# A change to a kernel

A Trainium2 kernel in raw Bass. Each change is traced through the code before it is run; then its result is given, and at the end why.

## The inputs

From the reference program:

~~~python
kernel_name = 'mk_recurrent_d2_jaxref_r8_4f5700'
~~~

The reference program's inputs, by name, type and shape:

~~~text
L0_attn_x: float32 [16, 256, 128]
L0_attn_Wq: float32 [128, 512]
L0_attn_Wk: float32 [128, 512]
L0_attn_Wv: float32 [128, 128]
L0_attn_Wg: float32 [128, 128]
L0_attn_Wgk1: float32 [128, 16]
L0_attn_Wgk2: float32 [16, 512]
L0_attn_bgk2: float32 [512]
L0_attn_Wo: float32 [128, 128]
L0_attn_gnw: float32 [32]
L0_ffn_Wg: float32 [8, 128]
L0_ffn_W1: float32 [8, 512, 128]
L0_ffn_b1: float32 [8, 512]
L0_ffn_Wo: float32 [128, 256]
L0_ffn_bo: float32 [128]
L1_attn_w_qkv: float32 [128, 384]
L1_attn_w_proj: float32 [128, 128]
L1_ffn_router_w: float32 [16, 128]
L1_ffn_router_bias: float32 [16]
L1_ffn_bank_mag: float32 [16, 128, 256]
L1_ffn_bank_freq: float32 [16, 128, 256]
L1_ffn_bank_phase: float32 [16, 256]
L1_ffn_bank_down: float32 [16, 256, 128]
L1_ffn_norm_w: float32 [128]
~~~

## The kernel

This version passes the check below. Parts that the changes do not touch are left out, as marked.

~~~python
import concourse.bass as bass
from concourse import mybir
from contextlib import ExitStack
F32 = mybir.dt.float32
BF16 = mybir.dt.bfloat16
I32 = mybir.dt.int32
ACT = mybir.ActivationFunctionType
ALU = mybir.AluOpType
AX = mybir.AxisListType.X
BLOCKED = "blocked"
NT = 32
NB = 16
NG = 8
E0, E1 = 8, 16
G0, G1 = 18, 20
TWO_PI = 6.2831845
INV2PI = 0.15915494309189535
MAGIC = 12582912.0
TABLES = {ACT.Exp: ("exp", "ln"), ACT.Tanh: ("exp",), ACT.Ln: ("ln",), ACT.Sin: ("sin",)}
class Tok:
    def __init__(self, sem=None, val=None, at=0.0):
        self.sem, self.val, self.at, self.used = sem, val, at, False
class Queues:
    ENG = ("pe", "act", "dve", "pool", "sp")
    def __init__(self, nc, ctx):
        self.sem = {e: ctx.enter_context(nc.semaphore(f"done_{e}")) for e in self.ENG}
        self.q = {e: [] for e in self.ENG}
        self.rings = {}
        self.two = {e: [] for e in self.ENG}
        self.clock = {e: 0.0 for e in self.ENG}
        self.latest = 0.0
        self.nc, self.ctx = nc, ctx
    def _flat(self, waits):
        ws = []
        for w in waits:
            ws += w if isinstance(w, (list, tuple)) else [w]
        for w in ws:
            w.used = True
        return ws
    def _time(self, e, ws, us, more=0.0):
        begin = max([self.clock[e]] + [w.at + 0.15 for w in ws])
        self.clock[e] = begin + us
        end = begin + us + more
        self.latest = max(self.latest, end)
        return end
    def op(self, e, f, *waits, us=0.2):
        ws = self._flat(waits)
        t = Tok(self.sem[e])
        if e != "pe":
            if len(self.two[e]) == 2:
                w = self.two[e].pop(0)
                w.used = True
                ws.append(w)
            self.two[e].append(t)
        t.at = self._time(e, ws, us, 0.1 if e == "pe" else 0.0)
        self.q[e].append((ws, f, t, 1))
        return t
    def dma(self, e, f, ring, n, *waits, us=0.6, more=2.0):
        r = self.rings.setdefault(ring, [[], 0])
        if len(r[0]) < n:
            r[0].append([self.ctx.enter_context(self.nc.semaphore(f"dma_{ring}{len(r[0])}")), None])
        slot = r[0][r[1] % n]
        r[1] += 1
        ws = self._flat(([slot[1]] if slot[1] else [],) + waits)
        t = Tok(slot[0], (slot[1].val if slot[1] else 0) + 16, self._time(e, ws, us, more))
        t.used = True
# ... lines 67 to 69 left out
    def count(self):
        for e in self.ENG:
            n = 0
            for _, _, t, inc in self.q[e]:
                if inc == 1 and t.used:
                    n += 1
                    t.val = n
    def write(self, e, eng):
        seen = {}
        for ws, f, t, inc in self.q[e]:
            need = {}
            for w in ws:
                k = id(w.sem)
                if w.val > seen.get(k, 0) and w.val > need.get(k, (None, 0))[1]:
                    need[k] = (w.sem, w.val)
            for k, (s, v) in need.items():
                eng.wait_ge(s, v)
                seen[k] = v
            if f is None:
                continue
            ins = f(eng)
            if t.used:
                ins.then_inc(t.sem, inc)
class Bank:
    def __init__(self, t):
        self.t, self.free = t, []
class Buf:
    def __init__(self, ap, free=()):
        self.ap, self.free = ap, list(free)
def build(nc, A, out):
    ctx = ExitStack()
    with ctx:
        Q = Queues(nc, ctx)
        op, dma = Q.op, Q.dma
        words = 53200
        arena = ctx.enter_context(nc.sbuf_tensor("arena", [128, words], F32))
        at = [0]
        def sb(n, dt=F32):
            w = n if dt in (F32, I32) else (n + 1) // 2
            o = at[0]
            at[0] += w
            assert at[0] <= words, at[0]
            v = arena[:, o:o + w]
            return v if dt == F32 else v.bitcast(dt)
        banks = [Bank(ctx.enter_context(nc.psum_tensor(f"bank{i}", [128, 512], F32))) for i in range(8)]
        rings = {"A1": [banks[0:2], 0], "A2": [banks[2:4], 0], "A3": [banks[4:5], 0],
                 "B1": [banks[5:7], 0], "B2": [banks[7:8], 0]}
        def take(r):
            s = rings[r]
            b = s[0][s[1] % len(s[0])]
            s[1] += 1
            return b
        def mm(o, l, r, *w, start=True, stop=True):
            us = max(64, r.free_size()) / 2400 * (4 if r.dtype == F32 else 1)
            return op("pe", lambda e: e.matmul(o, l, r, start=start, stop=stop, skip_group_check=True), *w, us=us)
        def tr(o, i, ident, *w):
            return op("pe", lambda e: e.transpose(o, i, ident), *w, us=0.055)
        table = [None]
        def act(o, i, f, *w, scale=1.0, bias=0.0):
            us = 0.08 + i.free_size() * 0.00083
            have = TABLES.get(f)
            if have and table[0] not in have:
                table[0] = have[0]
                us += 1.28
            if not isinstance(bias, float):
                us += 0.09
            if f == ACT.Copy:
                return op("act", lambda e: e.activation(o, i, f, scale=scale), *w, us=us)
            return op("act", lambda e: e.activation(o, i, f, scale=scale, bias=bias), *w, us=us)
        def cost(eng, a):
            return 0.07 + a.free_size() * (0.00104 if eng == "dve" else 0.002)
        def tt(o, a, b, f, *w, eng="dve"):
            return op(eng, lambda e: e.tensor_tensor(o, a, b, f), *w, us=cost(eng, o))
        def ts(o, a, s1, s2, f1, f2, *w, eng="dve"):
            if s2 is None:
                return op(eng, lambda e: e.tensor_scalar(o, a, s1, None, f1), *w, us=cost(eng, o))
            return op(eng, lambda e: e.tensor_scalar(o, a, s1, s2, f1, f2), *w, us=cost(eng, o))
        def stt(o, a, s, b, f1, f2, *w):
            return op("dve", lambda e: e.scalar_tensor_tensor(o, a, s, b, f1, f2), *w, us=cost("dve", o))
        def cp(o, i, *w, eng="dve"):
            return op(eng, lambda e: e.tensor_copy(o, i), *w, us=cost(eng, o))
        def red(o, i, f, *w, negate=None):
            if negate:
                return op("dve", lambda e: e.tensor_reduce(o, i, AX, f, negate=True), *w, us=cost("dve", i))
            return op("dve", lambda e: e.tensor_reduce(o, i, AX, f), *w, us=cost("dve", i))
        def power(o, i, n, *w):
            return op("pool", lambda e: e.tensor_tensor(o, i, half[:, 0:n], ALU.pow), *w, t_half, us=0.3 + 0.17 * n)
        def recip(o, i, *w):
            return op("dve", lambda e: e.reciprocal(o, i), *w, us=0.1 + 0.007 * i.free_size())
        def fill(o, v, *w):
            return op("pool", lambda e: e.memset(o, v), *w, us=cost("pool", o))
        def bc(ap, axis, shape):
            return ap.unsqueeze(axis).to_broadcast(shape)
        def load(o, i, *w, us=0.6, more=2.5):
            return dma("sp", lambda e: e.dma_start(o, i), "ld", 24, *w, us=us, more=more)
# ... lines 165 to 177 left out
        identb = sb(128, BF16)
        trib = sb(128, BF16)
        onesb = sb(128, BF16)
        negb = sb(128, BF16)
        negTb = sb(128, BF16)
# ... lines 183 to 196 left out
        nscr = Buf(sb(512))
# ... lines 198 to 221 left out
        MF = sb(16384, BF16).rearrange("p (z c) -> p z c", z=2)
        stage1 = [Buf(sb(1024)) for _ in range(2)]
        rsc1 = Buf(arena[:, at[0]:at[0] + 6144])
        DN = sb(4096)
# ... lines 226 to 230 left out
        ub = [Buf(xnf[:, 2048 + 1024 * i:3072 + 1024 * i]) for i in range(2)]
        X1 = max(X1, at[0])
        at[0] = X1
        W1 = sb(8192, BF16).rearrange("p (z c) -> p z c", z=2)
# ... lines 235 to 238 left out
        hb = [Buf(sb(1024)) for _ in range(2)]
        yb0 = [Buf(sb(512)) for _ in range(2)]
        stage0 = yb0
        Y1 = at[0]
        at[0] = X1
        bufQs = Buf(sb(1024, BF16).rearrange("p (u c) -> p u c", u=2))
        bufKs = Buf(sb(1024, BF16).rearrange("p (u c) -> p u c", u=2))
        bufQK = [Buf(sb(2048, BF16).rearrange("p (z g q) -> p z g q", z=2, g=4)) for _ in range(2)]
        bufQ2 = [Buf(sb(1024, BF16).rearrange("p (g q) -> p g q", g=4)) for _ in range(2)]
        bufVe = [Buf(sb(288).rearrange("p (t h c) -> p t h c", t=2, h=16)) for _ in range(2)]
        PT = [Buf(sb(3072)) for _ in range(2)]
        ry = Buf(sb(32))
        yt = Buf(sb(256))
        yT = Buf(sb(256))
        at[0] = max(Y1, at[0])
        xTb = [Buf(sb(1024, BF16).rearrange("p (z c) -> p z c", z=2)) for _ in range(2)]
        print("words", X0, X1, Y1, at[0])
        xs = [nc.dram_tensor(f"xs{l}", (G * 512, 128), F32).ap() for l, G in enumerate((G0, G1))]
        ys = [nc.dram_tensor(f"ys{l}", (G * 512, 128), F32).ap() for l, G in enumerate((G0, G1))]
        xd = A["x"].rearrange("(t p) d -> p t d", p=128)
        t_x = [load(x[:, 0:4, :], xd[:, 0:4, :])]
        t_cst = load(cst, A["cst"])
        t_x += [load(x[:, 4 * g:4 * g + 4, :], xd[:, 4 * g:4 * g + 4, :]) for g in range(1, NG)]
        t_gk1, t_gk2 = load(Wgk1, A["Wgk1"]), load(Wgk2[0:17, :], A["Wgk2"])
        t_wq, t_wk, t_wvg = load(Wq, A["Wq"]), load(Wk, A["Wk"]), load(Wvg, A["Wvg"])
# ... lines 264 to 273 left out
        t_trib = cp(trib, tri, t_cst)
        t_onb = cp(onesb, ones, t_cst)
        t_ngb = cp(negb, negm_c, t_cst)
        t_ngTb = cp(negTb, negmT_c, t_cst)
        def split(dst, src, st, tok0, n=1024):
            done = []
            for c in range(src.shape[1] // n):
                b = st[c % 2]
                b_ap = b.ap[:, 0:n]
                tl = load(b_ap, src[:, n * c:n * c + n], b.free, tok0)
                hi, lo = dst[:, 0, n * c:n * c + n], dst[:, 1, n * c:n * c + n]
                t1 = act(hi, b_ap, ACT.Copy, tl)
                t2 = tt(lo, b_ap, hi, ALU.subtract, t1)
                b.free = [t2]
                done.append(t2)
                yield
            return done
        tw1 = []
        def weights0():
            tw1.extend((yield from split(W1, A["W1"], stage0, [], 512)))
        zt = [[], []]
        def zeros():
            for l, G in enumerate((G0, G1)):
                v = xs[l].rearrange("(p r) d -> p (r d)", p=128)
                n = G * 512
                for o in range(0, n, 1024):
                    m = min(1024, n - o)
                    zt[l].append(dma("sp", lambda e, v=v, o=o, m=m: e.dma_start(v[:, o:o + m], zero[:, 0:m]), "zf", 20, t_zero))
                    yield
        t_wos = ts(Wo, Wo, gnw, 0.5, ALU.mult, ALU.mult, t_wo, t_gnw)
        st = [stats[:, 16 * i:16 * i + 16] for i in range(12)]
        t_n = [[None] * NG, [None] * NG]
        t_xT = [[None] * NG, [None] * NG]
        def norm(l, g, ready, free):
            k = st[g % 4]
            mu, va, rs = k[:, 0:4], k[:, 4:8], k[:, 8:12]
            xg, xo = x[:, 4 * g:4 * g + 4, :], xn[:, 4 * g:4 * g + 4, :]
            sq = nscr.ap.rearrange("p (t d) -> p t d", t=4)
            t = red(mu, xg, ALU.add, ready)
            t = ts(mu, mu, 1.0 / 128, None, ALU.mult, None, t)
            t = tt(xo, xg, bc(mu, 2, [128, 4, 128]), ALU.subtract, t, free)
            yield
            t = act(sq, xo, ACT.Square, t, nscr.free)
            t = red(va, sq, ALU.add, t)
            nscr.free = [t]
            t = ts(va, va, 1.0 / 128, 1e-5, ALU.mult, ALU.add, t)
# ... lines 320 to 332 left out
        def route(l, E, rs_):
            R = rs_.ap
            free = rs_.free
            o = [0]
            def s(n, dt=F32):
                w = n if dt == F32 else (n + 1) // 2
                v = R[:, o[0]:o[0] + w]
                o[0] += w
                return v if dt == F32 else v.bitcast(dt)
# ... lines 342 to 357 left out
            O = s(2 * n, BF16)
# ... lines 359 to 375 left out
            N = 64 * E
# ... lines 377 to 434 left out
            w1, w2, ws = wts[l]
            t = tt(q, m[1], m[0], ALU.subtract, t3)
            t = act(q, q, ACT.Exp, t)
            if l == 0:
                tz = red(z, cexp, ALU.add, t_e)
                tz = recip(z, z, tz)
                t = tt(q, q, z, ALU.mult, t, tz)
                t = tt(ix, q, z, ALU.add, t)
                t = ts(ix, ix, 1e-9, None, ALU.add, None, t)
                t = recip(ix, ix, t)
                t = tt(w1, z, ix, ALU.mult, t)
                t = tt(w2, q, ix, ALU.mult, t)
                t = tt(ws, w1, w2, ALU.add, t)
            else:
                t = ts(ix, q, 1.0, None, ALU.add, None, t)
                t = recip(w1, ix, t)
                t = tt(w2, q, w1, ALU.mult, t)
            t_w[l] = t
            rs_.free = [t, t_ei, t3, t_slot]
            yield
        t_w = [None, None]
        def scatter(l):
            toks = []
            for t_ in range(NT):
                for k in range(2):
                    toks.append(dma("pool", lambda e, t_=t_, k=k: e.indirect_dma_start(
                        xs[l][:, :], bass.IndirectOffsetOnAxis(ap=slot_i[l][:, 32 * k + t_:32 * k + t_ + 1], axis=0),
                        xn[:, t_, :], None), "sc", 16, res[l], t_n[l][t_ // 4], zt[l], us=1.05, more=2.5))
                if t_ % 4 == 3:
                    yield
            scat[l] = toks
        s_tok = [[None] * NG, [None] * NG]
        n1, n2 = [0], [0]
        part_of = {}
        def gla1():
            for b in range(NB):
                i2 = b % 2
                while t_xT[0][b // 2] is None or n2[0] < b - 1:
                    yield BLOCKED
                cols = slice(256 * b, 256 * b + 256)
                tx = t_xT[0][b // 2]
                k = take("A1")
                t = mm(k.t[0:16, 0:256], Wgk1, xnT[:, cols], tx, t_gk1, k.free)
                G = g1T[i2]
                t_g1 = act(G.ap[0:16, :], k.t[0:16, 0:256], ACT.Copy, t, t_one, G.free)
# ... lines 480 to 499 left out
                P, N = bufP[i2], bufN
# ... lines 501 to 514 left out
                for hp in range(2):
                    hs = slice(512 * hp, 512 * hp + 512)
                    k = take("A1")
                    for h in range(2):
                        hh = 2 * hp + h
                        t = mm(k.t[:, 256 * h:256 * h + 256], Wk[:, 128 * hh:128 * hh + 128], xnT[:, cols], t_wk, k.free)
                    t_k = tt(ki.ap[:, hs], k.t[:, :], N.ap[:, hs], ALU.mult, t, t_N, ki.free)
                    k.free = [t_k]
                    yield
                N.free = [t_k]
                v = bufV[i2]
                k = take("A1")
                for u in range(2):
                    t = mm(k.t[:, 256 * u:256 * u + 256], xnT[:, 256 * b + 128 * u:256 * b + 128 * u + 128], Wvg, t_wvg, k.free)
                kv = k.t[:, :].rearrange("p (u z c) -> p u z c", u=2, z=2)
                v3 = v.ap.rearrange("p (u c) -> p u c", u=2)
                t_v = act(v3, kv[:, :, 0, :], ACT.Copy, t, v.free)
                gr = gring[b // 2 % 2]
                gv = gr.ap.rearrange("p (w u c) -> p w u c", w=2, u=2)[:, b % 2]
                t_g = act(gv, kv[:, :, 1, :], ACT.Copy, t, gr.free if b % 2 == 0 else [])
                k.free = [t_g]
                part_of[b] = (t_q, t_k, t_v, t_g)
                n1[0] = b + 1
                yield
        def gla2():
            for b in range(NB):
                while n1[0] <= b:
                    yield BLOCKED
                i2 = b % 2
                t_q, t_k, t_v, t_g = part_of[b]
                P, qg, ki, v, AT, kT = bufP[i2], bufQ[i2], bufK[i2], bufV[i2], bufAT, bufKT
                q4 = qg.ap.rearrange("p (h c) -> p h c", h=4)
                k4 = ki.ap.rearrange("p (h c) -> p h c", h=4)
                for u in range(2):
                    us = slice(128 * u, 128 * u + 128)
                    k = take("A2")
                    for h in range(4):
                        t_tr = tr(k.t[:, 128 * h:128 * h + 128], k4[:, h, us], ident, t_k, t_cst, k.free)
# ... lines 553 to 555 left out
                for u in range(2):
                    us = slice(128 * u, 128 * u + 128)
                    k = take("A2")
                    for h in range(4):
                        t = mm(k.t[:, 128 * h:128 * h + 128], k4[:, h, us], q4[:, h, us], t_q, t_k, k.free)
                    t_A = tt(AT.ap[:, 512 * u:512 * u + 512].rearrange("p (h c) -> p h c", h=4),
                             k.t[:, :].rearrange("p (h c) -> p h c", h=4), bc(maskA, 1, [128, 4, 128]), ALU.mult, t, AT.free, t_cst)
                    k.free = [t_A]
                    yield
# ... lines 565 to 573 left out
                S = bufS
# ... lines 575 to 643 left out
        def rows(l, g, xsb):
            b = xsb[g % 2]
            src = xs[l][512 * g:512 * g + 512, :].rearrange("(j p) d -> p j d", p=128)
            return dma("sp", lambda e: e.dma_start(b.ap.rearrange("p (j d) -> p j d", j=4), src), "xs", 2, scat[l], b.free)
        def turn(l, g, xsb, ld):
            k = take("B2")
            for j in range(4):
                t = tr(k.t[:, 128 * j:128 * j + 128], xsb[g % 2].ap[:, 128 * j:128 * j + 128], ident, ld, k.free)
            xsb[g % 2].free = [t]
            b = xTb[g % 2]
            t = act(b.ap[:, 0, :], k.t[:, :], ACT.Copy, t, b.free)
            t = tt(b.ap[:, 1, :], k.t[:, :], b.ap[:, 0, :], ALU.subtract, t)
            k.free = [t]
            return t
# ... lines 658 to 660 left out
            def f(e):
                v = e.value_load(ei[l][0:1, 4 * g + j:4 * g + j + 1], min_val=0, max_val=E - 1)
                for c in range(4):
                    hi = W[:, 0, bass.DynSlice(v * 512 + 128 * c, 128)]
                    lo = W[:, 1, bass.DynSlice(v * 512 + 128 * c, 128)]
                    o = k.t[:, 128 * c:128 * c + 128]
                    e.matmul(o, hi, b.ap[:, 0, c4], start=True, stop=False, skip_group_check=True)
                    e.matmul(o, hi, b.ap[:, 1, c4], start=False, stop=False, skip_group_check=True)
                    r = e.matmul(o, lo, b.ap[:, 0, c4], start=False, stop=True, skip_group_check=True)
                return r
            return op("pe", f, *w, us=0.9)
        def store(l, g, k, yb, t):
            y = yb[g % 2]
            t = cp(y.ap, k.t[:, :], t, y.free)
            k.free = [t]
            dst = ys[l][512 * g:512 * g + 512, :].rearrange("(j p) d -> p j d", p=128)
            t = dma("sp", lambda e: e.dma_start(dst, y.ap.rearrange("p (j d) -> p j d", j=4)), "ys", 8, t)
            y.free = [t]
            return t
        def ffn0_up():
            while 0 not in scat:
                yield BLOCKED
            while len(tw1) < 8:
                yield BLOCKED
            for b in xTb + thb + hb:
                b.free = b.free + rsc0.free
            xsb0[0].free = xsb0[1].free = rsc0.free
            ld = {0: rows(0, 0, xsb0), 1: rows(0, 1, xsb0)}
            t_turn = turn(0, 0, xsb0, ld[0])
            yield
            for g in range(G0):
                while up_done[1] < g - 1:
                    yield BLOCKED
                h = hb[g % 2]
                cur = t_turn
                for j in range(4):
                    k = take("B1")
                    t = up(0, E0, W1, g, j, k, cur, tw1, tab[0], k.free)
                    th = thb[j % 2]
                    tile = 4 * g + j
                    for c in range(2):
                        t2 = act(th.ap[:, 128 * c:128 * c + 128], k.t[:, 256 + 128 * c:384 + 128 * c], ACT.Tanh, t, th.free,
                                 scale=0.5, bias=bt[:, 80 * (2 + c) + tile:80 * (2 + c) + tile + 1])
                    t2 = ts(th.ap, th.ap, 1.0, None, ALU.add, None, t2)
                    for c in range(2):
                        t_h = stt(h.ap[:, 256 * j + 128 * c:256 * j + 128 * c + 128], k.t[:, 128 * c:128 * c + 128],
                                  bt[:, 80 * c + tile:80 * c + tile + 1], th.ap[:, 128 * c:128 * c + 128], ALU.add, ALU.mult, t2, h.free)
                    th.free = [t_h]
                    k.free = [t_h]
                    if j == 2 and g + 1 < G0:
                        t_turn = turn(0, g + 1, xsb0, ld[g + 1])
                        if g + 2 < G0:
                            ld[g + 2] = rows(0, g + 2, xsb0)
                    yield
                xTb[g % 2].free = [t]
                h_tok[0, g] = t_h
                up_done[0] = g + 1
        def ffn0_down():
            outs = []
            while up_done[0] == 0:
                yield BLOCKED
            yb0[0].free = yb0[0].free + tw1
            yb0[1].free = yb0[1].free + tw1
            for g in range(G0):
                while up_done[0] <= g:
                    yield BLOCKED
                h = hb[g % 2]
                k = take("B2")
                for j in range(4):
                    for c in range(2):
                        t = mm(k.t[:, 128 * j:128 * j + 128], h.ap[:, 256 * j + 128 * c:256 * j + 128 * c + 128], Wo0[:, c, :], h_tok[0, g], t_wo0, k.free,
                               start=(c == 0), stop=(c == 1))
                    if j == 1:
                        yield
                h.free = [t]
                outs.append(store(0, g, k, yb0, t))
                up_done[1] = g + 1
                yield
            ydone[0] = outs
        x_tok = [[None] * NG, [None] * NG]
        got_of = {}
        def fetch(l, g):
            sc = cbuf[g % 2]
            Y = sc.ap.rearrange("p (k t d) -> p k t d", k=2, t=4)
            got = []
            for t_ in range(4 * g, 4 * g + 4):
                for k in range(2):
                    got.append(dma("pool", lambda e, t_=t_, k=k: e.indirect_dma_start(
                        Y[:, k, t_ % 4, :], None, ys[l][:, :],
                        bass.IndirectOffsetOnAxis(ap=slot_i[l][:, 32 * k + t_:32 * k + t_ + 1], axis=0)),
                        "ga", 16, ydone[l], sc.free, us=1.05, more=2.5))
            got_of[l, g] = got
        def fetches(l):
            while l not in ydone:
                yield BLOCKED
            if l == 0:
                cbuf[0].free = tab[0]
            for g in range(NG):
                while g >= 2 and x_tok[l][g - 2] is None:
                    yield BLOCKED
                fetch(l, g)
                yield
        def comb(l, g):
# ... lines 764 to 766 left out
            Y = sc.ap.rearrange("p (k t d) -> p k t d", k=2, t=4)
# ... lines 768 to 800 left out
        m_of = {}
        def mha_init():
            l0y = ydone[0]
            for b in (bufQs, bufKs, *bufQK, *bufQ2, *bufVe, *PT, ry, yt, yT):
                b.free = list(l0y)
            t1 = fill(bufQs.ap, 0.0, l0y)
            t2 = fill(bufKs.ap, 1.0, l0y)
            t3 = [fill(b.ap, 1.0, l0y) for b in bufVe]
            return t1, t2, t3
        def mha1():
# ... lines 811 to 813 left out
            for b in range(NB):
                while t_xT[1][b // 2] is None or m2[0] < b - 1:
                    yield BLOCKED
                QK = bufQK[b % 2]
                V = bufVe[b % 2]
                for u in range(2):
                    tl = 2 * b + u
                    k = take("A1")
                    t = mm(k.t[:, 0:384], xnT[:, 128 * tl:128 * tl + 128], Wqkv, t_xT[1][b // 2], t_qkv, k.free)
                    pq = k.t[:, 0:128].rearrange("p (h c) -> p h c", h=16)
                    pk = k.t[:, 128:256].rearrange("p (h c) -> p h c", h=16)
                    q = bufQs.ap[:, u, :].rearrange("p (h z c) -> p h z c", h=16, z=4)
                    kk = bufKs.ap[:, u, :].rearrange("p (h y z c) -> p h y z c", h=16, y=2, z=2)
                    sh = [128, 16, 2, 8]
                    t1 = act(q[:, :, 0:2, :], bc(pq, 2, sh), ACT.Copy, t, bufQs.free, t_qs0)
                    t2 = act(kk[:, :, :, 0, :], bc(pk, 2, sh), ACT.Copy, t, bufKs.free, t_ks0)
                    t3 = act(V.ap[:, u, :, 0:8], k.t[:, 256:384].rearrange("p (h c) -> p h c", h=16), ACT.Copy, t, V.free, t_ve)
                    t4 = tt(q[:, :, 2, :], pq, q[:, :, 0, :], ALU.subtract, t1, t3)
                    t5 = tt(kk[:, :, 0, 1, :], pk, kk[:, :, 0, 0, :], ALU.subtract, t2, t3)
                    k.free = [t5]
                    yield
                    k = take("A1")
                    kb = k.t[:, :].bitcast(BF16)
                    for z, src in ((0, bufQs), (1, bufKs)):
                        for g in range(4):
                            t = tr(kb[:, 512 * z + 128 * g:512 * z + 128 * g + 128], src.ap[:, u, 128 * g:128 * g + 128], identb, t4, t5, t_idb, k.free)
                    t6 = cp(QK.ap[:, :, :, 128 * u:128 * u + 128], kb.rearrange("p (z g q) -> p z g q", z=2, g=4), t, QK.free)
                    k.free = [t6]
                    yield
                bufKs.free = [t]
                tm = []
                for u, rnd in ((0, 0), (1, 0), (1, 1)):
                    gs = range(4) if u == 0 else range(2 * rnd, 2 * rnd + 2)
                    w = 128 * (u + 1)
                    for i in range(4):
                        k = take("A1")
                        p = slice(32 * i, 32 * i + 24)
                        for n, g in enumerate(gs):
                            mm(k.t[:, w * n:w * n + w], QK.ap[p, 0, g, 128 * u:128 * u + 128], QK.ap[p, 1, g, 0:w], t6, k.free,
                               start=(n == 0), stop=False)
                        kv = k.t[:, :].rearrange("p (n c) -> p n c", c=w)
                        t = mm(kv[:, :, w - 128:w], identb, bc(negb, 1, [128, len(gs), 128]), t_ngb, start=False)
                        mo = bufQs.ap[:, u, :].rearrange("p (g i c) -> p g i c", g=4, i=4)[:, gs[0]:gs[0] + len(gs), i, 24]
                        t = red(mo, kv, ALU.max, t, negate=True)
                        k.free = [t]
                        tm.append(t)
                        yield
                Q2 = bufQ2[b % 2]
                k = take("A1")
                kb = k.t[:, :].bitcast(BF16)
                for u in range(2):
                    for g in range(4):
                        t = tr(kb[:, 256 * g + 128 * u:256 * g + 128 * u + 128], bufQs.ap[:, u, 128 * g:128 * g + 128], identb, tm, k.free)
                t7 = act(Q2.ap, kb.rearrange("p (g q) -> p g q", g=4), ACT.Copy, t, Q2.free)
                k.free = [t7]
                bufQs.free = [t]
                m_of[b] = (t6, t7, t3)
                m1[0] = b + 1
                yield
        def mha2():
            sc = 8 ** -0.5
            for b in range(NB):
                while m1[0] <= b:
                    yield BLOCKED
                t6, t7, t_v = m_of[b]
                KT, Q2 = bufQK[b % 2].ap[:, 1], bufQ2[b % 2].ap
                V = bufVe[b % 2]
                ko = None
                for r in range(2):
                    B = PT[r]
                    P = (B.ap[:, 0:2048].rearrange("p (i g q) -> p i g q", g=2, i=4),
                         B.ap[:, 2048:3072].rearrange("p (i g q) -> p i g q", g=2, i=4))
                    te = []
                    for kt in range(2):
                        w = 256 - 128 * kt
                        for i in range(4):
                            k = take("A2")
                            p = slice(32 * i, 32 * i + 25)
                            for n in range(2):
                                mm(k.t[:, w * n:w * n + w], KT[p, 2 * r + n, 128 * kt:128 * kt + 128], Q2[p, 2 * r + n, 128 * kt:256], t6, t7, k.free,
                                   start=(n == 0), stop=False)
                            kv = k.t[:, 0:2 * w].rearrange("p (n c) -> p n c", c=w)
                            t = mm(kv[:, :, 0:128], identb, bc(negTb, 1, [128, 2, 128]), t_ngTb, start=False)
                            t2 = act(P[kt][:, i], kv, ACT.Exp, t, B.free, scale=sc)
                            k.free = [t2]
                            te.append(t2)
                            yield
                    if r == 1:
                        bufQK[b % 2].free = [t]
                        bufQ2[b % 2].free = [t]
                    ko = take("A3")
                    ov = ko.t[:, 0:144].rearrange("p (u h c) -> p u h c", u=2, h=8)
                    for i in range(4):
                        for n in range(2):
                            h, hl = 8 * r + 4 * n + i, 4 * n + i
                            mm(ov[:, 0, hl, :], P[0][:, i, n, 0:128], V.ap[:, 0, h, :], te, t_v, ko.free)
                            mm(ov[:, 1, hl, :], P[0][:, i, n, 128:256], V.ap[:, 0, h, :], start=True, stop=False)
                            t = mm(ov[:, 1, hl, :], P[1][:, i, n, :], V.ap[:, 1, h, :], start=False, stop=True)
                        yield
                    B.free = [t]
                    if r == 1:
                        V.free = [t]
                    r3 = ry.ap[:, 16 * r:16 * r + 16].rearrange("p (u h) -> p u h", u=2)
                    t1 = recip(r3, ov[:, :, :, 8:9].rearrange("p u h o -> p u (h o)"), t, ry.free if r == 0 else [])
                    y4 = yt.ap.rearrange("p (u h c) -> p u h c", u=2, h=16)[:, :, 8 * r:8 * r + 8, :]
                    t2 = tt(y4, ov[:, :, :, 0:8], bc(r3, 3, [128, 2, 8, 8]), ALU.mult, t1, yt.free if r == 0 else [])
                    ko.free = [t2]
                    yield
                ry.free = [t2]
                m2[0] = b + 1
                k = take("A2")
                for u in range(2):
                    t = tr(k.t[:, 128 * u:128 * u + 128], yt.ap[:, 128 * u:128 * u + 128], ident, t2, k.free)
                yt.free = [t]
                t3 = act(yT.ap, k.t[:, 0:256], ACT.Copy, t, yT.free)
                k.free = [t3]
                yield
                k = take("A2")
                for u in range(2):
                    t = mm(k.t[:, 128 * u:128 * u + 128], yT.ap[:, 128 * u:128 * u + 128], Wproj, t3, t_proj, k.free)
                yT.free = [t]
                t4 = act(s_all[:, 2 * b:2 * b + 2, :].rearrange("p t d -> p (t d)"), k.t[:, 0:256], ACT.Copy, t, x_tok[0][b // 2])
                k.free = [t4]
                if b % 2:
                    s_tok[1][b // 2] = t4
                yield
        tmf, t_dn = [], []
        def weights1():
            while s_tok[0][NG - 1] is None:
                yield BLOCKED
            for b in stage1:
                b.free = [s_tok[0][NG - 1]]
            tmf.extend((yield from split(MF, A["MF"], stage1, [s_tok[0][NG - 1]])))
            while 1 not in tab or t_w[1] is None:
                yield BLOCKED
            t_dn.append(load(DN, A["DN"], rsc1.free))
        up1 = [0, 0]
        def ffn1_up():
            while 1 not in scat or not t_dn:
                yield BLOCKED
            end0 = [s_tok[0][NG - 1]]
            for b in tb + ub:
                b.free = scat[1] + t_xT[1]
            for b in rbuf:
                b.free = rsc1.free
            for b in xsb1 + yb1:
                b.free = rsc1.free + end0
            ld = {0: rows(1, 0, xsb1), 1: rows(1, 1, xsb1)}
            t_turn = turn(1, 0, xsb1, ld[0])
            yield
            for g in range(G1):
                while up1[1] < g - 1:
                    yield BLOCKED
                T, U, R = tb[g % 2], ub[g % 2], rbuf[g % 2]
                cur = t_turn
                for j in range(4):
                    k = take("B1")
                    cs = slice(256 * j, 256 * j + 256)
                    t = up(1, E1, MF, g, j, k, cur, tmf, tab[1], k.free)
                    act(T.ap[:, cs], k.t[:, 0:256], ACT.Tanh, t, T.free)
                    act(U.ap[:, cs], k.t[:, 256:512], ACT.Abs, t, U.free)
                    t1 = act(R.ap[:, cs], k.t[:, 256:512], ACT.Relu, t, R.free, scale=INV2PI)
                    k.free = [t1]
                    if j == 2 and g + 1 < G1:
                        t_turn = turn(1, g + 1, xsb1, ld[g + 1])
                        if g + 2 < G1:
                            ld[g + 2] = rows(1, g + 2, xsb1)
                    yield
                xTb[g % 2].free = [t]
                t_up[g] = t1
                up1[0] = g + 1
        t_up = {}
        def ffn1_mid():
            for g in range(G1):
                while up1[0] <= g:
                    yield BLOCKED
                T, U, R = tb[g % 2].ap, ub[g % 2].ap, rbuf[g % 2].ap
                t_r = []
                for c in range(2):
                    rc = R.rearrange("p (j c q) -> p j c q", j=4, c=2)[:, :, c, :]
                    pc = pht[:, 80 * c + 4 * g:80 * c + 4 * g + 4]
                    t_r.append(tt(rc, rc, bc(pc, 2, [128, 4, 128]), ALU.add, t_up[g], tab[1], eng="pool"))
                t = act(U, U, ACT.Exp, t_up[g], scale=-1.0)
                Q.q["act"].append(([], lambda e: e.preload_act_table_set("natural_log_exp_and_others"), Tok(), 0))
                t = act(U, U, ACT.Ln, t, bias=1.0)
                yield
                t = stt(R, U, INV2PI, R, ALU.mult, ALU.add, t, t_r)
                t = ts(U, R, MAGIC, None, ALU.add, None, t)
                t = stt(U, U, MAGIC, R, ALU.subtract, ALU.subtract, t)
                rbuf[g % 2].free = [t]
                yield
                t = act(U, U, ACT.Sin, t, scale=-TWO_PI)
                t_h = tt(T, T, U, ALU.mult, t, eng="pool")
                ub[g % 2].free = [t_h]
                h_tok[1, g] = t_h
                yield
        def ffn1_down():
            outs = []
            for g in range(G1):
                while (1, g) not in h_tok:
                    yield BLOCKED
                k = take("B2")
                for j in range(4):
                    def down(e, k=k, j=j, g=g):
                        v = e.value_load(ei[1][0:1, 4 * g + j:4 * g + j + 1], min_val=0, max_val=E1 - 1)
                        for c in range(2):
                            h0 = 256 * j + 128 * c
                            m = e.matmul(k.t[:, 128 * j:128 * j + 128], tb[g % 2].ap[:, h0:h0 + 128],
                                         DN[:, bass.DynSlice(v * 256 + 128 * c, 128)], start=(c == 0), stop=(c == 1), skip_group_check=True)
                        return m
                    t = op("pe", down, h_tok[1, g], t_dn, k.free, us=0.5)
                    if j == 1:
                        yield
                tb[g % 2].free = [t]
                outs.append(store(1, g, k, yb1, t))
                up1[1] = g + 1
                yield
            ydone[1] = outs
        late = {}
        def first():
            for g in range(NG):
                yield from norm(0, g, [t_x[g]], [])
            yield from route(0, E0, rsc0)
            yield from scatter(0)
        def mid():
            for g in range(NG):
                while x_tok[0][g] is None:
                    yield BLOCKED
                yield from norm(1, g, [x_tok[0][g]], scat[0] + [s_tok[0][g]])
            rsc1.free = [s_tok[0][NG - 1]]
            late["ph"] = load(phe[0:16, :], A["phase"], cbuf[1].free)
            yield from route(1, E1, rsc1)
            cbuf[1].free = tab[1]
            yield from scatter(1)
        def combs(l, odd):
            for g in range(odd, NG, 2):
                yield from comb(l, g)
        def last():
            od = out.rearrange("(t p) d -> p t d", p=128)
            for g in range(NG):
                while x_tok[1][g] is None:
                    yield BLOCKED
                dma("sp", lambda e, g=g: e.dma_start(od[:, 4 * g:4 * g + 4, :], x[:, 4 * g:4 * g + 4, :]), "out", 8, x_tok[1][g])
        def merge(gens):
            live = [[0.0, n, g] for n, g in enumerate(gens)]
            while live:
                for z in sorted(live, key=lambda z: (z[0], z[1])):
                    Q.latest = 0.0
                    try:
                        r = next(z[2])
                    except StopIteration:
                        live.remove(z)
                        break
                    if r is not BLOCKED:
                        z[0] = max(z[0], Q.latest)
                        break
                else:
                    raise RuntimeError("all streams wait")
        def prelude():
            yield
            late["wo0"] = load(Wo0, A["Wo0"])
            late["bo"] = load(bo_b, A["bo"])
            late["qkv"] = load(Wqkv, A["Wqkv"])
            late["proj"] = load(Wproj, A["Wproj"])
            late["rb"] = load(rb, A["rb"])
            late["nw"] = load(nw, A["nw"])
        for _ in zeros():
            pass
        for _ in prelude():
            pass
        t_wo0, t_bo, t_qkv, t_proj, t_rb, t_nw = (late[k] for k in ("wo0", "bo", "qkv", "proj", "rb", "nw"))
        t_wo0 = ts(Wo0, Wo0, 0.5, None, ALU.mult, None, t_wo0, eng="pool")
        rsc0.free = []
        merge([first(), weights0(), gla1(), gla2(), ffn0_up(), ffn0_down(), fetches(0), combs(0, 0), combs(0, 1), mid(), mha1(), mha2(), weights1(), ffn1_up(), ffn1_mid(), ffn1_down(), fetches(1), combs(1, 0), combs(1, 1), last()])
        ends = [s[1] for r in Q.rings.values() for s in r[0]]
        Q.q["sp"].append((ends, None, Tok(), 0))
        Q.count()
        block = ctx.enter_context(nc.Block())
        @block.tensor
        def _(eng):
            Q.write("pe", eng)
        @block.scalar
        def _(eng):
            Q.write("act", eng)
        @block.vector
        def _(eng):
            Q.write("dve", eng)
        @block.gpsimd
        def _(eng):
            Q.write("pool", eng)
        @block.sync
        def _(eng):
            Q.write("sp", eng)
def _layout(v):
# ... lines 1108 to 1116 left out
    a["gnw"] = c(np.tile(v["L0_attn_gnw"], 4)[:, None])
# ... lines 1118 to 1139 left out
def kernel(**inputs):
# ... lines 1141 to 1146 left out
    for name, a in _layout({k: np.asarray(z) for k, z in inputs.items()}).items():
        arrays[f"in_{name}"] = a
        aps[name] = nc.dram_tensor(f"in_{name}", a.shape, mb.dt.from_np(a.dtype), kind="ExternalInput").ap()
    out = nc.dram_tensor("out_x", (4096, 128), mb.dt.float32, kind="ExternalOutput").ap()
# ... lines 1151 to 1154 left out
~~~

## The check

Each version is built for the chip and then run in the instruction-level simulator with its race detector on. The run must end, and the outputs must be finite and agree with the reference within bounds. A version can fail by a data race, a semaphore race, a deadlock, NaN or inf, wrong values, a read of memory that it has not written, or a refusal by the build. The simulator fills memory that was never written with NaN and refuses most reads of bytes that still belong to an earlier tile. The race detector takes semaphore waits and drains, with what follows from them, as order. Queue order serves between TensorE's matmuls and transposes, except in the row-tile case below; on another engine it does not order a compute instruction's write after an earlier compute instruction's read, whatever the distance. It also counts as data races, when nothing orders them, two engines on one PSUM bank and 32-partition quadrant, reads included; two matmuls from different row tiles of one tiling mode into one bank and quadrant; and two Pool instructions in which different Q7 cores both read or both write the same 16 partitions, the cores being counted from each operand's start partition. A wait on an engine's compute instruction covers its earlier compute instructions. Most reads of SBUF or PSUM bytes last written under another tensor's name are refused, padding included.

## Change 1, to the kernel above

~~~diff
--- before.py
+++ after.py
@@ -245,7 +245,7 @@
         bufKs = Buf(sb(1024, BF16).rearrange("p (u c) -> p u c", u=2))
         bufQK = [Buf(sb(2048, BF16).rearrange("p (z g q) -> p z g q", z=2, g=4)) for _ in range(2)]
         bufQ2 = [Buf(sb(1024, BF16).rearrange("p (g q) -> p g q", g=4)) for _ in range(2)]
-        bufVe = [Buf(sb(288).rearrange("p (t h c) -> p t h c", t=2, h=16)) for _ in range(2)]
+        bufVe = [Buf(sb(544, BF16).rearrange("p (t h c) -> p t h c", t=2, h=16)) for _ in range(2)]
         PT = [Buf(sb(3072)) for _ in range(2)]
         ry = Buf(sb(32))
         yt = Buf(sb(256))
@@ -293,6 +293,8 @@
             tw1.extend((yield from split(W1, A["W1"], stage0, [], 512)))
         zt = [[], []]
         def zeros():
+            while len(tw1) < 8:
+                yield BLOCKED
             for l, G in enumerate((G0, G1)):
                 v = xs[l].rearrange("(p r) d -> p (r d)", p=128)
                 n = G * 512
@@ -454,6 +456,8 @@
             yield
         t_w = [None, None]
         def scatter(l):
+            while len(zt[l]) < (G0, G1)[l] // 2:
+                yield BLOCKED
             toks = []
             for t_ in range(NT):
                 for k in range(2):
@@ -830,7 +834,9 @@
                     t3 = act(V.ap[:, u, :, 0:8], k.t[:, 256:384].rearrange("p (h c) -> p h c", h=16), ACT.Copy, t, V.free, t_ve)
                     t4 = tt(q[:, :, 2, :], pq, q[:, :, 0, :], ALU.subtract, t1, t3)
                     t5 = tt(kk[:, :, 0, 1, :], pk, kk[:, :, 0, 0, :], ALU.subtract, t2, t3)
-                    k.free = [t5]
+                    pv = k.t[:, 256:384].rearrange("p (h c) -> p h c", h=16)
+                    t3 = tt(V.ap[:, u, :, 8:16], pv, V.ap[:, u, :, 0:8], ALU.subtract, t3)
+                    k.free = [t3]
                     yield
                     k = take("A1")
                     kb = k.t[:, :].bitcast(BF16)
@@ -845,18 +851,20 @@
                 for u, rnd in ((0, 0), (1, 0), (1, 1)):
                     gs = range(4) if u == 0 else range(2 * rnd, 2 * rnd + 2)
                     w = 128 * (u + 1)
-                    for i in range(4):
-                        k = take("A1")
-                        p = slice(32 * i, 32 * i + 24)
+                    for i0 in (0, 2):
+                        two = [(i, take("A1")) for i in (i0, i0 + 1)]
                         for n, g in enumerate(gs):
-                            mm(k.t[:, w * n:w * n + w], QK.ap[p, 0, g, 128 * u:128 * u + 128], QK.ap[p, 1, g, 0:w], t6, k.free,
-                               start=(n == 0), stop=False)
-                        kv = k.t[:, :].rearrange("p (n c) -> p n c", c=w)
-                        t = mm(kv[:, :, w - 128:w], identb, bc(negb, 1, [128, len(gs), 128]), t_ngb, start=False)
-                        mo = bufQs.ap[:, u, :].rearrange("p (g i c) -> p g i c", g=4, i=4)[:, gs[0]:gs[0] + len(gs), i, 24]
-                        t = red(mo, kv, ALU.max, t, negate=True)
-                        k.free = [t]
-                        tm.append(t)
+                            for i, k in two:
+                                p = slice(32 * i, 32 * i + 24)
+                                mm(k.t[:, w * n:w * n + w], QK.ap[p, 0, g, 128 * u:128 * u + 128], QK.ap[p, 1, g, 0:w], t6, k.free,
+                                   start=(n == 0), stop=False)
+                        for i, k in two:
+                            kv = k.t[:, :].rearrange("p (n c) -> p n c", c=w)
+                            t = mm(kv[:, :, w - 128:w], identb, bc(negb, 1, [128, len(gs), 128]), t_ngb, start=False)
+                            mo = bufQs.ap[:, u, :].rearrange("p (g i c) -> p g i c", g=4, i=4)[:, gs[0]:gs[0] + len(gs), i, 24]
+                            t = red(mo, kv, ALU.max, t, negate=True)
+                            k.free = [t]
+                            tm.append(t)
                         yield
                 Q2 = bufQ2[b % 2]
                 k = take("A1")
@@ -870,6 +878,7 @@
                 m_of[b] = (t6, t7, t3)
                 m1[0] = b + 1
                 yield
+        pt_of, pv = {}, [0]
         def mha2():
             sc = 8 ** -0.5
             for b in range(NB):
@@ -877,58 +886,94 @@
                     yield BLOCKED
                 t6, t7, t_v = m_of[b]
                 KT, Q2 = bufQK[b % 2].ap[:, 1], bufQ2[b % 2].ap
-                V = bufVe[b % 2]
-                ko = None
                 for r in range(2):
+                    while pv[0] < 2 * b + r - 1:
+                        yield BLOCKED
                     B = PT[r]
                     P = (B.ap[:, 0:2048].rearrange("p (i g q) -> p i g q", g=2, i=4),
                          B.ap[:, 2048:3072].rearrange("p (i g q) -> p i g q", g=2, i=4))
                     te = []
                     for kt in range(2):
                         w = 256 - 128 * kt
-                        for i in range(4):
-                            k = take("A2")
-                            p = slice(32 * i, 32 * i + 25)
+                        for i0 in (0, 2):
+                            two = [(i, take("A2")) for i in (i0, i0 + 1)]
                             for n in range(2):
-                                mm(k.t[:, w * n:w * n + w], KT[p, 2 * r + n, 128 * kt:128 * kt + 128], Q2[p, 2 * r + n, 128 * kt:256], t6, t7, k.free,
-                                   start=(n == 0), stop=False)
-                            kv = k.t[:, 0:2 * w].rearrange("p (n c) -> p n c", c=w)
-                            t = mm(kv[:, :, 0:128], identb, bc(negTb, 1, [128, 2, 128]), t_ngTb, start=False)
-                            t2 = act(P[kt][:, i], kv, ACT.Exp, t, B.free, scale=sc)
-                            k.free = [t2]
-                            te.append(t2)
+                                for i, k in two:
+                                    p = slice(32 * i, 32 * i + 25)
+                                    mm(k.t[:, w * n:w * n + w], KT[p, 2 * r + n, 128 * kt:128 * kt + 128], Q2[p, 2 * r + n, 128 * kt:256], t6, t7, k.free,
+                                       start=(n == 0), stop=False)
+                            for i, k in two:
+                                kv = k.t[:, 0:2 * w].rearrange("p (n c) -> p n c", c=w)
+                                t = mm(kv[:, :, 0:128], identb, bc(negTb, 1, [128, 2, 128]), t_ngTb, start=False)
+                                t2 = act(P[kt][:, i], kv, ACT.Exp, t, B.free, scale=sc)
+                                k.free = [t2]
+                                te.append(t2)
                             yield
                     if r == 1:
                         bufQK[b % 2].free = [t]
                         bufQ2[b % 2].free = [t]
+                    pt_of[b, r] = te
+        def mha3():
+            while len(tmf) < 8:
+                yield BLOCKED
+            for z in stage1:
+                z.free = z.free + tmf
+            for b in range(NB):
+                V = bufVe[b % 2]
+                for r in range(2):
+                    while (b, r) not in pt_of:
+                        yield BLOCKED
+                    t_v = m_of[b][2]
+                    te = pt_of[b, r]
+                    B = PT[r]
+                    P = (B.ap[:, 0:2048], B.ap[:, 2048:3072])
+                    lows = (stage1[r], nscr)
+                    L = (stage1[r].ap.bitcast(BF16), nscr.ap.bitcast(BF16))
+                    H, t_l = [], []
+                    for kt in range(2):
+                        H.append(P[kt].bitcast(BF16).rearrange("p (n z) -> p n z", z=2)[:, :, 1])
+                        n = 1024 >> kt
+                        for c in range(2):
+                            cs = slice(n * c, n * c + n)
+                            t_l.append(tt(L[kt][:, cs], P[kt][:, cs], H[kt][:, cs], ALU.subtract, te[4 * kt:4 * kt + 4], lows[kt].free))
+                    yield
                     ko = take("A3")
-                    ov = ko.t[:, 0:144].rearrange("p (u h c) -> p u h c", u=2, h=8)
+                    ov = ko.t[:, 0:272].rearrange("p (u h c) -> p u h c", u=2, h=8)
                     for i in range(4):
                         for n in range(2):
                             h, hl = 8 * r + 4 * n + i, 4 * n + i
-                            mm(ov[:, 0, hl, :], P[0][:, i, n, 0:128], V.ap[:, 0, h, :], te, t_v, ko.free)
-                            mm(ov[:, 1, hl, :], P[0][:, i, n, 128:256], V.ap[:, 0, h, :], start=True, stop=False)
-                            t = mm(ov[:, 1, hl, :], P[1][:, i, n, :], V.ap[:, 1, h, :], start=False, stop=True)
-                        yield
-                    B.free = [t]
+                            o0, o1 = (2 * i + n) * 256, (2 * i + n) * 128
+                            for W, st_, en_ in ((H, True, False), (L, False, True)):
+                                mm(ov[:, 0, hl, :], W[0][:, o0:o0 + 128], V.ap[:, 0, h, :], te, t_l, t_v, ko.free, start=st_, stop=en_)
+                            for kt, W, o in ((0, H, o0 + 128), (0, L, o0 + 128), (1, H, o1), (1, L, o1)):
+                                t = mm(ov[:, 1, hl, :], W[kt][:, o:o + 128], V.ap[:, kt, h, :],
+                                       start=(kt == 0 and W is H), stop=(kt == 1 and W is L))
+                        if i % 2:
+                            yield
+                    B.free = [t] + t_l
+                    stage1[r].free = [t]
+                    nscr.free = [t]
+                    pv[0] = 2 * b + r + 1
                     if r == 1:
                         V.free = [t]
                     r3 = ry.ap[:, 16 * r:16 * r + 16].rearrange("p (u h) -> p u h", u=2)
-                    t1 = recip(r3, ov[:, :, :, 8:9].rearrange("p u h o -> p u (h o)"), t, ry.free if r == 0 else [])
                     y4 = yt.ap.rearrange("p (u h c) -> p u h c", u=2, h=16)[:, :, 8 * r:8 * r + 8, :]
-                    t2 = tt(y4, ov[:, :, :, 0:8], bc(r3, 3, [128, 2, 8, 8]), ALU.mult, t1, yt.free if r == 0 else [])
+                    t1 = recip(r3, ov[:, :, :, 16:17].rearrange("p u h o -> p u (h o)"), t, ry.free if r == 0 else [])
+                    t2 = cp(y4, ov[:, :, :, 8:16], t, yt.free if r == 0 else [])
+                    t2 = tt(y4, y4, ov[:, :, :, 0:8], ALU.add, t2)
                     ko.free = [t2]
+                    t2 = tt(y4, y4, bc(r3, 3, [128, 2, 8, 8]), ALU.mult, t1, t2)
                     yield
                 ry.free = [t2]
                 m2[0] = b + 1
-                k = take("A2")
+                k = take("A3")
                 for u in range(2):
                     t = tr(k.t[:, 128 * u:128 * u + 128], yt.ap[:, 128 * u:128 * u + 128], ident, t2, k.free)
                 yt.free = [t]
                 t3 = act(yT.ap, k.t[:, 0:256], ACT.Copy, t, yT.free)
                 k.free = [t3]
                 yield
-                k = take("A2")
+                k = take("A3")
                 for u in range(2):
                     t = mm(k.t[:, 128 * u:128 * u + 128], yT.ap[:, 128 * u:128 * u + 128], Wproj, t3, t_proj, k.free)
                 yT.free = [t]
@@ -1077,14 +1122,12 @@
             late["proj"] = load(Wproj, A["Wproj"])
             late["rb"] = load(rb, A["rb"])
             late["nw"] = load(nw, A["nw"])
-        for _ in zeros():
-            pass
         for _ in prelude():
             pass
         t_wo0, t_bo, t_qkv, t_proj, t_rb, t_nw = (late[k] for k in ("wo0", "bo", "qkv", "proj", "rb", "nw"))
         t_wo0 = ts(Wo0, Wo0, 0.5, None, ALU.mult, None, t_wo0, eng="pool")
         rsc0.free = []
-        merge([first(), weights0(), gla1(), gla2(), ffn0_up(), ffn0_down(), fetches(0), combs(0, 0), combs(0, 1), mid(), mha1(), mha2(), weights1(), ffn1_up(), ffn1_mid(), ffn1_down(), fetches(1), combs(1, 0), combs(1, 1), last()])
+        merge([first(), weights0(), zeros(), gla1(), gla2(), ffn0_up(), ffn0_down(), fetches(0), combs(0, 0), combs(0, 1), mid(), mha1(), mha2(), mha3(), weights1(), ffn1_up(), ffn1_mid(), ffn1_down(), fetches(1), combs(1, 0), combs(1, 1), last()])
         ends = [s[1] for r in Q.rings.values() for s in r[0]]
         Q.q["sp"].append((ends, None, Tok(), 0))
         Q.count()
~~~

### Trace

1. Hunks in order.
 - `bufVe` goes from 288 fp32 words to 544 bf16, viewed as [2,16,17].
 - `zeros` now blocks on `tw1`, `scatter` blocks on `zt[l]`, and `zeros()` joins `merge`.
 - `mha1` adds a DVE subtract into V columns 8:16 and sets `k.free = [t3]`.
 - The `mha1` score loop takes two A1 banks at a time, and the `mha2` score loop two A2 banks.
 - The PV half becomes `mha3`, gated by `pt_of`, `pv` and `tmf`. It puts low parts in `stage1[r]` and `nscr`, uses 272 columns of A3, and moves the transpose and projection to A3.

2. V shape and init: 2·16·17 = 544 bf16 is 272 words per buffer, less than before. `fill(b.ap, 1.0, l0y)` writes all 17 columns, so column 16 holds the ones. ACT writes 0:8 and the new DVE op writes 8:16 after ACT `t3`. `m_of[b]` carries the last DVE `t3` (u=1), which covers u=0 on the same engine. That chain reaches the fill through ACT's `t_ve` wait. Every byte has a writer before the PE reads.

3. Bank release in `mha1`: could the bank be reused while DVE or ACT still reads it? The new `t3` is behind `t4` and `t5` on DVE and waits on the last ACT read, itself behind the other two. `k.free = [t3]` covers all six reads, its own included. `pv` there is local to `mha1`, so the outer list `pv` is untouched. This closes.

4. Zero fill: `xs[0]` has n = 18·512 = 9216, so 9 chunks, and 18//2 = 9. `xs[1]` has 10240, 10 chunks, and 20//2 = 10. W1 is 4096 columns split by 512, so `tw1` reaches 8. `weights0` needs neither `zeros` nor `scatter`, so no cycle forms, and the scatter DMAs still wait on `zt[l]`. The definition of `zero` is left out.

5. Paired score loops: `two` takes two consecutive entries of a two-bank ring, with no yield before both get their `free`. For i0=0, row tile 0 writes one bank and row tile 32 the other. The full-height mask matmul then accumulates into each. Different row tiles never share a bank inside the pair, and the next pair waits on `k.free` from DVE or ACT. The start flag is n==0 only, once per bank, so it cannot clear a partial sum of its own bank, and a start clears only its own bank. This holds.

6. PT reuse: `mha2` for (b, r) blocks until `pv[0] >= 2b+r-1`. For (1,0) it needs 1, meaning (0,0) has been issued and `B.free = [t] + t_l` set. For (15,1) it needs 30, so (14,1) is done. The last exp still waits on `B.free`. `mha1` blocks on `m2[0]`, set in `mha3` after `V.free`. No circular gate appears.

7. PV numbers: P[0] offset (2i+n)·256 and P[1] offset (2i+n)·128 match the `(i g q)` views. H is the upper bf16 half of each fp32, step 2, 2-byte aligned, which the Trainium skill's SBUF page allows for bf16. L holds 2048 bf16 in `stage1[r]` and 1024 in the 512-word `nscr`. The output is 2·8·17 = 272 fp32 = 1088 bytes, inside one bank. Each group's start is followed by its own accumulating matmuls before the next start, and finished data survive, since the PSUM page says start clears bits and not data.

8. Normalisation: `cp`, the add and `recip` read A3 on DVE after PE `t`. `ko.free` is the add, behind the others. Each elementwise op has at most one PSUM tensor. The A3 transpose and projection wait on that free token and on ACT's. This is ordered.

9. `stage1`: MF is 8192 columns by 1024, hence 8 tokens, so `len(tmf) < 8` ends once `split` has been issued. `z.free + tmf` orders the first L write after its DVE reads. Later L writes wait on `[t]` of PE. No printed later user of `stage1` appears.

10. `nscr`: does anyone else use it while `mha3` holds it? `norm` does: `t = act(sq, xo, ACT.Square, t, nscr.free)`, then `red`, then `nscr.free = [t]`. `norm(1, g)` is issued by `mid`, as each `x_tok[0][g]` appears. `mha1` starts when `t_xT[1][0]` exists, after only group 0. So `mid` with g = 1..7 is live beside `mha3`, unless `tmf` holds `mha3` back past group 7.

11. Is `tmf` such a gate? It needs `s_tok[0][7]` plus eight chunks at roughly 2 to 3 µs each in the model. The layer-0 gathers behind `x_tok[0]` cost 8·1.05 = 8.4 µs of Pool per group, about 67 µs in all, and start only at `ydone[0]`. Nothing in the printed gates makes the start of `mha3` wait for `norm(1,7)`. By these costs the first `mha3` rounds fall among groups 1 to 7.

12. Interleaving by hand: `mha3` (0,0) issues its L subtracts, four DVE ops, two into `nscr`, and yields without changing `nscr.free`. Two more yields follow, at i=1 and i=3, before `nscr.free = [t]`. If `mid` resumes in any of these gaps, its Square waits on its own DVE `t` and on the old `nscr.free`: an earlier `red`, or the previous round's PE token. Neither names the present L writes or the PV matmuls that read `nscr`. The two-deep wait in `op` is ACT's own queue.

13. So ACT can overwrite all 512 words while PE reads their bf16 view, with no token of those matmuls among the Square's waits. Its wait on DVE `t` may incidentally cover the L write, but it does not name the current PE reads. Queue order does not help, as the engines differ. Sixteen blocks of two rounds have three gaps each, and seven norms are to be placed among them, so a miss is unlikely though possible, since `merge` goes by estimated time.

14. Remaining places: `nscr` is only 512 words and fully covered by both users, so no unwritten read arises. The left-out part of `norm` follows the printed `nscr.free` assignment and cannot protect a write already issued.

15. Forecast: the shared `nscr`, released in `free` only after the yields, is the leading fault, met as unordered ACT writes against PE reads. Overwritten low parts would also disturb values, but the race detector should report first. The main doubt is whether the issue order ever lands in a gap.

Verdict before the run: it fails with a data race (chance of passing: 17 in 100).

### Result

The version failed with a data race.

~~~text
RaceCondition: Single-core race (core 0)
WRITE(arena) without proper synchronization with prior op WRITE(arena) which is Activation instruction #504, but this WRITE is only synchronized with Activation instructions through #502.
Prior Instruction I-20202 : ACT Activation wait:S[done_act]>=502 out=[dt.float32@arena_set+19745:[[53200, 128], [1, 512]]] in=[dt.float32@arena_set+6656:[[53200, 128], [1, 512]], 0, 1, 0] func=ActivationFunctionType.Square  update:S[done_act]++1
Current Instruction I-23907 : DVE TensorTensor wait:S[done_dve]>=731 out=[dt.bfloat16@arena_set+39490:[[106400, 128], [1, 512]]] in=[dt.float32@arena_set+50497:[[53200, 128], [1, 512]], dt.bfloat16@arena_set+100995:[[106400, 128], [2, 512]]] op=AluOpType.subtract  update:S[done_dve]++1
~~~

## Trying a fix

Step 12 found this fault: `norm` yields after its subtraction, then Square #504 writes the 512 words at 19745 without waiting for the earlier-issued `mha3` subtract at bf16 39490. A hold on `nscr` across the yields of `mha3` must keep `norm` out until the PV token is stored.

~~~diff
--- before.py
+++ after.py
@@ -196,4 +196,5 @@
         pht = sb(2 * 80)
         nscr = Buf(sb(512))
+        nheld = [False]
         cbuf = [Buf(sb(1024)) for _ in range(2)]
         b1e, phe = cbuf[0].ap[:, 0:512], cbuf[1].ap[:, 0:256]
@@ -316,4 +317,6 @@
             t = tt(xo, xg, bc(mu, 2, [128, 4, 128]), ALU.subtract, t, free)
             yield
+            while nheld[0]:
+                yield BLOCKED
             t = act(sq, xo, ACT.Square, t, nscr.free)
             t = red(va, sq, ALU.add, t)
@@ -928,4 +931,5 @@
                     B = PT[r]
                     P = (B.ap[:, 0:2048], B.ap[:, 2048:3072])
+                    nheld[0] = True
                     lows = (stage1[r], nscr)
                     L = (stage1[r].ap.bitcast(BF16), nscr.ap.bitcast(BF16))
@@ -954,4 +958,5 @@
                     stage1[r].free = [t]
                     nscr.free = [t]
+                    nheld[0] = False
                     pv[0] = 2 * b + r + 1
                     if r == 1:
~~~

Each Square is now issued either before the four subtracts, which then wait on its `red`, or after `nscr.free` names the last PV matmul. `mha3` never yields BLOCKED while it holds the scratch, so the hold cannot stall the merge, and no memory is added. The remaining risks are a left-out user of `nscr` or of the `stage1` words, and a later fault that this race hid. These leave a pass more likely than not. Chance of passing: 77 in 100.

The patched version gave wrong values.

~~~text
output 0 (16, 256, 128): relative error 5.537e-02 (under 2e-2 is asked for); farthest at (10, 0, 7): 5.479499816894531 for -1.9371904134750366
~~~

### A second try, on top of the first

The race is gone; wrong values that it hid now show, with no race reported. The only printed slip that fits is a PSUM bank kept over a yield. `ffn0_down` and `ffn1_down` take the one `B2` bank, write columns 0 to 255, and yield at j == 1 with `k.free` still old. `turn` may then take the same bank, transpose over all 512 columns, and set `k.free`. The later matmuls reread `k.free`, wait for those readers and write columns 256 to 511, so all is ordered but `store` copies stale halves. The new streams likely moved `merge` into that gap. A repair must keep other users out until `free` is set; issuing the fill without a yield does. `mha3` keeps A3 likewise over its `i % 2` yields.

~~~diff
--- before.py
+++ after.py
@@ -738,6 +738,4 @@
                         t = mm(k.t[:, 128 * j:128 * j + 128], h.ap[:, 256 * j + 128 * c:256 * j + 128 * c + 128], Wo0[:, c, :], h_tok[0, g], t_wo0, k.free,
                                start=(c == 0), stop=(c == 1))
-                    if j == 1:
-                        yield
                 h.free = [t]
                 outs.append(store(0, g, k, yb0, t))
@@ -953,6 +951,4 @@
                                 t = mm(ov[:, 1, hl, :], W[kt][:, o:o + 128], V.ap[:, kt, h, :],
                                        start=(kt == 0 and W is H), stop=(kt == 1 and W is L))
-                        if i % 2:
-                            yield
                     B.free = [t] + t_l
                     stage1[r].free = [t]
@@ -1073,6 +1069,4 @@
                         return m
                     t = op("pe", down, h_tok[1, g], t_dn, k.free, us=0.5)
-                    if j == 1:
-                        yield
                 tb[g % 2].free = [t]
                 outs.append(store(1, g, k, yb1, t))
~~~

From each `take` to the new `free` no other stream can now issue, so `turn` and both down halves use B2 whole, and A3 is closed the same way. Tokens still point only to earlier-issued work, so no deadlock arises. The issue order shifts again, which could land in a similar gap in a left-out part, and the wrong values might have another source there. The arithmetic of `mha3` was found sound. Chance of passing: 73 in 100.

The patched version passed the check.

The first run after the hold shows no race. The last pass, not run on a chip, agrees with bank sharing, but the patch also shifts the issue order of the left-out parts. The patch cures and gives up the mid-fill yields. Among printed lines only `mha3` takes A3 in layer 1, so by them that hunk is a precaution. Parts of `norm`, `route` and `comb` are left out and may take a bank too, so which of the shared banks gave the wrong values is inferred. The "stale halves" are columns 0 to 255 overwritten by `turn`; of "the four subtracts" two wait on `red`. `take` still accepts a held bank.

## Why change 1 failed

The rule comes from the code: for its order after the earlier users of the scratch, a writer of `nscr` relies on the tokens in `nscr.free` when it is issued. Before the change only `norm` used `nscr` among the printed lines, and it has no yield between Square and the new token.

The order of issue follows from the message. Had Square and its `red` been queued before the subtract, DVE would already have waited for that Square at `red`; the message says that it had not. The simulator ran Square first. A chip would be harmed: the engines are independent, as the Trainium skill's architecture page states, and L bytes can replace squares before `red`, or squares the low parts.

The second fault has its own rule: a PSUM bank belongs to one stream from `take` until its `free` is renewed. Tokens order accesses; they do not keep another stream's data out of a half-filled bank. The base kernel had these yields too. It passed, likely because no `turn` fell into a gap whose overwrite counted, and the changed issue order likely ended that luck.

The trace in hindsight. The forecast was right. Steps 10 to 12 decided it. Step 1 wrongly lists `pv` among the gates of `mha3`: `mha3` sets `pv`, and it is `mha2` that waits on it, as step 6 says. Step 13 put PE reads against Square first; the run reported Square against the DVE write, so the wait that "may incidentally cover the L write" did not cover it. The PE pair has the same missing token but is not shown by this run. Step 15's doubt whether the issue order lands in a gap is settled: it did. Step 11's timing was a model estimate, with `s_tok[0]` set in left-out lines; step 4 left `zero` open. The trace checked the new code for bank reuse in steps 3, 5 and 8, but did not ask what a new issue order does to unchanged streams such as `ffn0_down` and `turn`. The wrong values after the first try likely came from there; the pass agrees with this but does not single it out.

To carry over. When a new generator borrows a scratch buffer or changes the order of issue, check for every buffer and PSUM bank, in unchanged generators too, whether any yield lies between its first write and the update of its `free` tokens, and whether another stream can take it there; a race detector can miss an overwrite that is fully ordered.
